# A change to a kernel

A Trainium2 kernel in raw Bass. Each change is traced through the code before it is run; then its result is given, and at the end why.

## The inputs

From the reference program:

~~~python
kernel_name = 'mk_gnn_ffn_d1_gnn_r8_1ae234'
~~~

The reference program's inputs, by name, type and shape:

~~~text
x: float32 [6250, 512]
src: int32 [100000]
dst: int32 [100000]
edge_attr_8: float32 [100000, 8]
L0_gnn_Wq: float32 [512, 512]
L0_gnn_bq: float32 [512]
L0_gnn_Wk: float32 [512, 512]
L0_gnn_bk: float32 [512]
L0_gnn_Wv: float32 [512, 512]
L0_gnn_bv: float32 [512]
L0_gnn_Wo: float32 [512, 512]
L0_gnn_bo: float32 [512]
L0_ffn_Wa: float32 [3, 160, 160]
L0_ffn_ba: float32 [3, 160]
L0_ffn_Ws: float32 [3, 160, 160]
L0_ffn_bs: float32 [3, 160]
~~~

## The kernel

This version passes the check below. Parts that the changes do not touch are left out, as marked.

~~~python
import concourse.bass as bass
from concourse import mybir
from contextlib import ExitStack
class Queue:
    def __init__(self, eng):
        self.eng, self.reached = eng, {}
    def wait_ge(self, sem, value):
        if value > self.reached.get(sem.name, 0):
            self.eng.wait_ge(sem, value)
            self.reached[sem.name] = value
def build(nc, x, src, dst, attr, wq, bq, wk, bk, wv, bv, wo, bo, waT, ba, wsT, bs, out):
    f32, i32 = mybir.dt.float32, mybir.dt.int32
    bf16, u16 = mybir.dt.bfloat16, mybir.dt.uint16
    ALU, ACT, AX = mybir.AluOpType, mybir.ActivationFunctionType, mybir.AxisListType
    N, E, D = 6250, 100000, 512
    W = 49
    TS = 782
    T = 832
    NB = T // 16
# ... lines 20 to 26 left out
    NCH = (TS + 7) // 8
    chn = [min(8, TS - 8 * c) for c in range(NCH)]
    NR = 8
# ... lines 30 to 33 left out
    with ctx:
# ... lines 35 to 38 left out
        def sem(name):
            return ctx.enter_context(nc.semaphore(name))
# ... lines 41 to 46 left out
        loTd = dram("lo_rows", (TS * 128,), bf16)
        srcTd = dram("src_rows", (TS * 128,), u16)
        loSd = dram("lo_sorted", (T * 128,), bf16)
        sfd = dram("seg_flags", (T * 128,), bf16)
        widd = dram("tile_window", (896,), i32)
        endd = dram("tile_ends", (2 * 896,), f32)
        R1 = sb("R1", [128, W * YW], f32)
        R2 = sb("R2", [128, T * REC], f32)
# ... lines 55 to 57 left out
        iotaF = sb("iotaF", [128, 128], f32)
# ... lines 59 to 62 left out
        widr = sb("widr", [8, T], i32)
# ... lines 64 to 68 left out
        PS = ctx.enter_context(nc.psum_tensor("banks", [128, 8 * 512], f32))
        BK = [PS[:, 512 * i:512 * i + 512] for i in range(8)]
        def carve(base, start=0):
# ... lines 72 to 79 left out
        def bcast_last(ap, n, m):
            return ap.rearrange("p (t a) -> p t a", a=1).broadcast_to([128, n, m])
# ... lines 82 to 85 left out
        low = a(128)
# ... lines 87 to 89 left out
        Bs = a(1536, bf16)
        ar = carve(R2)
        Bt = ar(3 * 48, bf16).rearrange("p (r n) -> p r n", r=3)
# ... lines 93 to 97 left out
        srcF = a(TS)
        hiF = a(TS)
# ... lines 100 to 102 left out
        ioX = tI[:, 0:128].bitcast(bf16).rearrange("p (g n r) -> p g n r", g=1, r=2)
# ... lines 104 to 121 left out
        Abf = [(a2 if i < 6 else ab)(8 * 128, bf16).rearrange("p (g n r) -> p g n r", n=128, r=2) for i in range(NR)]
        Bbf = [(a2 if i < 6 else ab)(8 * W, bf16).rearrange("p (g n r) -> p g n r", n=W, r=2) for i in range(NR)]
# ... lines 124 to 127 left out
        rank = a2(2 * 8).rearrange("p (a t) -> p a t", a=2)
# ... lines 129 to 131 left out
        scr = [a2(128) for _ in range(2)]
# ... lines 133 to 136 left out
        rowsS = [ar(1024, u16) for _ in range(3)]
        rowsL = [rowR[:, i // 2, 1024 * (i % 2):1024 * (i % 2) + 1024] for i in range(4)]
# ... lines 139 to 146 left out
        sInc = ar(W)
        z0 = ar(W)
        wI = ar(7).bitcast(i32)
        wF = ar(7)
        wC = ar(7 * W).rearrange("p (c n) -> p c n", n=W)
        HB = (0, 7)
        GK = (1, 2, 6)
        s_iota = sem("s_iota")
        s_cv = sem("s_cv")
        s_v = sem("s_v")
        s_z = sem("s_z")
        s_src, s_dst, s_def, s_attr, s_wqkv = sem("s_src"), sem("s_dst"), sem("s_def"), sem("s_attr"), sem("s_wqkv")
        s_edge = sem("s_edge")
        s_bias = sem("s_bias")
# ... lines 161 to 167 stand in the diff
        s_st = sems("s_st", 3)
        s_htot, s_hcopy = sem("s_htot"), sem("s_hcopy")
        s_wid, s_widr = sem("s_wid"), sem("s_widr")
        s_rl, s_rs = sems("s_rl", 4), sems("s_rs", 3)
        s_ab, s_sh, s_at = sem("s_ab"), sem("s_sh"), sem("s_at")
# ... lines 173 to 182 stand in the diff
            unit_s[c, 0] = first
            first += 1
            if c % 8 < 7:
                unit_s[c, 1] = first
                first += 1
# ... lines 188 to 193 stand in the diff
        L = R3[:, 0:T * 8].rearrange("p (b t h) -> p b t h", h=8, t=16)
        recS = R2[:, :].rearrange("p (b t r) -> p b t r", t=16, r=REC)
        recT = R2[:, :].rearrange("p (t r) -> p t r", r=REC)
        cw = carve(small, 1792)
        Wp = [cw(320, bf16) for _ in range(3)]
        Wr = cw(320)
# ... lines 200 to 218 left out
        ZB = c5(2 * 180).rearrange("p (k n) -> p k n", k=2)
# ... lines 220 to 233 left out
        VR = 16
# ... lines 235 to 238 left out
        EZ = c5(248)
        Yall = R1[:, :].rearrange("p (w n) -> p w n", n=YW)
        YB = [PS[:, 0:1024], PS[:, 1024:2048], PS[:, 2048:3072]]
# ... lines 242 to 269 left out
        s_bo, s_xb = s_bl, s_bv
# ... lines 271 to 283 left out
        def _(e):
# ... lines 285 to 293 left out
            q.wait_ge(s_iota, 3)
# ... lines 295 to 297 left out
            for n, w_ in enumerate((wq, wk, wv)):
                e.dma_start(W3[n], w_.rearrange("(c p) n -> p c n", p=128)).then_inc(s_wqkv, 16)
            q.wait_ge(s_trv, 14)
            for st, dd in ((stl, loTd), (stu, srcTd)):
                e.dma_start(dd[0:768 * 128].rearrange("(c p n) -> p c n", p=128, n=128), st[:, 0:6, :]).then_inc(s_rows, 16)
                e.dma_start(dd[768 * 128:TS * 128].rearrange("(p n) -> p n", n=128), st[0:14, 6, :]).then_inc(s_rows, 16)
# ... lines 304 to 307 left out
            def unit(u):
                if u >= UNITS:
                    return
                w, part = pv_unit(u)
                if part == 0:
                    if w + 3 < W:
                        load_x(w + 3)
                    return
                m = part - 1
                i = 3 * w + m
                n = rows_of[w]
                q.wait_ge(s_stv, i + 1)
                if m == 2:
                    q.wait_ge(s_cv, 10)
                e.dma_start(OUTS[m][128 * w:128 * w + n, :], stg[m][0:n, :]).then_inc(s_st[i % 3], 16)
            q.wait_ge(s_bias, 1)
            for w in range(3):
                load_x(w)
            for i, b_ in enumerate((bq, bk, bv)):
                e.dma_start(Bf[0:32, 16 * i:16 * i + 16], b_.rearrange("(p n) -> p n", n=16)).then_inc(s_bl, 16)
# ... lines 328 to 333 stand in the diff
            for pi_, (wT, bb) in enumerate(((waT, ba), (wsT, bs))):
                for k_, r_ in enumerate((0, 1, 35, 36)):
                    wload(W0[k_:k_ + 1, 128 * pi_:128 * pi_ + 128], wT[0, r_:r_ + 1, 0:128])
                    wload(W0[k_:k_ + 1, 256 + 32 * pi_:288 + 32 * pi_], wT[0, r_:r_ + 1, 128:160])
                W1 = (W1a, W1s)[pi_]
                wload(W1[:, 0:128], wT[1, 0:128, 0:128])
                wload(W1[:, 128 + 32 * pi_:160 + 32 * pi_], wT[1, 0:128, 128:160])
                wload(W1b[32 * pi_:32 * pi_ + 32, 128 * pi_:128 * pi_ + 128], wT[1, 128:160, 0:128])
                wload(W1b[32 * pi_:32 * pi_ + 32, 256 + 32 * pi_:288 + 32 * pi_], wT[1, 128:160, 128:160])
                wload(W2t[:, 4 * pi_ + 2 * pi_:4 * pi_ + 2 * pi_ + 2], wT[2, 0:128, 100:102])
                wload(W2t[32 * pi_:32 * pi_ + 32, 8 + 2 * pi_:10 + 2 * pi_], wT[2, 128:160, 100:102])
                for l in range(2):
# ... lines 346 to 380 stand in the diff
            for c in range(NCH - 4, NCH):
                q.wait_ge(s_sc[c % 4], sc_at[c])
            q.wait_ge(s_pj, 3 * W)
            q.wait_ge(s_stv, 3 * W)
            q.wait_ge(s_ridx, NCH)
            q.wait_ge(s_rank, TS)
# ... lines 387 to 391 left out
            def rows2(b_):
                e.dma_start(rowR[:, b_ % 2, :], loSd[2048 * b_:2048 * b_ + 2048]
                            .rearrange("(a n) -> a n", a=1).broadcast_to([128, 2048])).then_inc(s_r[b_ % 2], 16)
            def flags(b_):
                e.dma_start(sfr[b_ % 2][:, 0:128], sfd[2048 * b_:2048 * b_ + 2048].rearrange("(t a n) -> t a n", a=1, n=128)
                            .broadcast_to([16, 8, 128])).then_inc(s_sf[b_ % 2], 16)
            q.wait_ge(s_ss, 64)
            q.wait_ge(s_at, 2 * NCH)
# ... lines 400 to 405 left out
            for k in range(2):
                e.dma_start(endk[:, k, 0:6], ends[:, k, 0:6], allow_slow_non_contiguous=True).then_inc(s_lfe, 16)
                e.dma_start(endk[0:64, k, 6:7], ends[0:64, k, 6:7], allow_slow_non_contiguous=True).then_inc(s_lfe, 16)
            q.wait_ge(s_lfe, 64)
            e.dma_start(tAB[0:8, :, :], endd.rearrange("(a k t) -> a k t", a=1, k=2)[:, :, 0:T].broadcast_to([8, 2, T])).then_inc(s_lfe, 16)
# ... lines 411 to 432 left out
            e.dma_start(boB, bo.rearrange("(a n) -> a n", a=1).broadcast_to([128, 512])).then_inc(s_bo, 16)
# ... lines 434 to 455 left out
        def _(e):
            q = Queue(e)
            e.iota(iotaI, pattern=[[1, 128]], base=0, channel_multiplier=0).then_inc(s_iota, 1)
            e.iota(pI, pattern=[[0, 1]], base=0, channel_multiplier=1).then_inc(s_iota, 1)
            e.memset(R2[:, TAIL * 8:TS * 8], 0.0).then_inc(s_iota, 1)
# ... lines 461 to 474 stand in the diff
                q.wait_ge(s_def, 16)
                q.wait_ge(s_ridx, c + 1)
                for j in range(chn[c]):
                    e.indirect_dma_start(recd, bass.IndirectOffsetOnAxis(ap=ridx[:, c % 4, j:j + 1], axis=0), rec[:, 8 * c + j, :], None).then_inc(s_sc[c % 4], 16)
            q.wait_ge(s_loS, 2)
# ... lines 480 to 496 left out
            def f_xs(w):
                n = rows_of[w]
                q.wait_ge(s_xn, w + 1)
                e.tensor_tensor(xr[w % XR][0:n, :], xr[w % XR][0:n, :], xn[w % 4][0:n, :], ALU.add).then_inc(s_xs, 1)
            def f_xb(w):
# ... lines 502 to 504 left out
                e.tensor_tensor(xr[w % XR][0:n, :], xr[w % XR][0:n, :], boB[0:n, :], ALU.add).then_inc(s_xb, 1)
# ... lines 506 to 513 left out
        def _(e):
            q = Queue(e)
            def unit(u):
                if u >= UNITS:
                    return
                w, part = pv_unit(u)
                if part == 0:
                    if w + 1 < W:
                        ln_root(w + 1)
                    n = rows_of[w]
                    q.wait_ge(s_pt, w + 1)
                    q.wait_ge(s_pj, 3 * (w - 2) + 3)
                    e.copy(xT[w % 2][:, :, 0:n], BK[3][:, :].rearrange("p (c n) -> p c n", c=4)[:, :, 0:n]).then_inc(s_xT, 1)
                    return
                m = part - 1
                n = rows_of[w]
                i = 3 * w + m
                bank = BK[4 + i % 2]
                to, of = stg[m][0:n, :], bank[0:n, :]
                if m == 2:
                    to, of = stV[0:n, :, 0:64], of.rearrange("p (h d) -> p h d", d=64)
                q.wait_ge(s_pj, i + 1)
                q.wait_ge(s_st[i % 3], 16 * (i // 3))
                e.activation(to, of, ACT.Copy, scale=0.125 if m == 0 else 1.0).then_inc(s_stv, 1)
# ... lines 538 to 542 left out
            for c in range(NCH + AHEAD):
                if c == 9:
                    q.wait_ge(s_attr, 48)
                    e.copy(rec[:, :, 0:8], at8.rearrange("p (t h) -> p t h", h=8)).then_inc(s_bias, 1)
                if c == 32:
                    ln_root(0)
                if c < NCH and c % 6 == 2:
                    n = chn[c]
                    q.wait_ge(s_edge, 4)
                    q.wait_ge(s_cv, 9)
                    q.wait_ge(s_hist, c - NR + 1)
                    for j in range(n):
                        e.activation(Abf[c % NR][:, j // 2, :, j % 2], iotaF[:, :], ACT.Abs, bias=nlo0[:, 8 * c + j:8 * c + j + 1]).then_inc(s_habs, 1)
                    nabs += n
                    q.wait_ge(s_habs, nabs)
                    e.activation(Abf[c % NR][:, 0:n // 2, :, :], Abf[c % NR][:, 0:n // 2, :, :], ACT.Relu, bias=one1[:, 0:1], scale=-1.0).then_inc(s_ha, 1)
                if c - AHEAD in unit_h:
                    unit(unit_h[c - AHEAD])
            def s_at_of(c):
                n = chn[c]
                q.wait_ge(s_rl[c % 4], 16 * (c // 4 + 1))
                q.wait_ge(s_sg, c - 2)
                e.activation(AT[c % 3][:, 0:n, :], rowsL[c % 4][:, 0:128 * n].rearrange("p (t n) -> p t n", n=128),
                             ACT.Abs, bias=npidx[:, 0:1]).then_inc(s_at, 1)
                q.wait_ge(s_at, 2 * c + 1)
                e.activation(AT[c % 3][:, 0:n, :], AT[c % 3][:, 0:n, :], ACT.Relu, bias=one1[:, 0:1], scale=-1.0).then_inc(s_at, 1)
            s_at_of(0)
            s_at_of(1)
            for c in range(NCH):
                if c + 2 < NCH:
                    s_at_of(c + 2)
                for k in range(2):
                    if (c, k) in unit_s:
                        unit(unit_s[c, k])
            q.wait_ge(s_pj, 3 * W)
            q.wait_ge(s_psel, NCH)
            q.wait_ge(s_rank, TS)
# ... lines 580 to 635 left out
            def p2_pva(t):
# ... lines 637 to 639 left out
                for h in range(HA2, 8):
                    ins = e.activation(heads(Vr[t % VR], h, h + 1), heads(Vr[t % VR], h, h + 1), ACT.Copy, scale=ph[:, h:h + 1])
# ... lines 642 to 659 left out
            def f_FT(g):
                FB = BK[3].bitcast(bf16)
                for i, w in enumerate(pair(g)):
# ... lines 663 to 668 left out
                    ins = e.copy(o, v)
                ins.then_inc(s_FT, 1)
            def f_h1r(g):
                C = 256 * len(pair(g))
                for k_, m_ in enumerate((128, 128, 64)):
                    q.wait_ge(s_h1, 3 * g + k_ + 1)
                    q.wait_ge(s_h2, 3 * g)
                    e.activation(h1[k_][0:m_, 0:C], BK[4 + k_][0:m_, 0:C], ACT.Relu, bias=b01[0:m_, k_:k_ + 1]).then_inc(s_h1r, 1)
            def f_h2r(g, k_):
                C = 256 * len(pair(g))
                m_ = 64 if k_ == 2 else 128
                q.wait_ge(s_h2, 3 * g + k_ + 1)
                q.wait_ge(s_h3, g)
                e.activation(h2[k_][0:m_, 0:C], BK[4 + k_][0:m_, 0:C], ACT.Relu, bias=b01[0:m_, 3 + k_:4 + k_]).then_inc(s_h2r, 1)
# ... lines 683 to 712 left out
        def _(e):
# ... lines 714 to 717 left out
            q.wait_ge(s_iota, 1)
            e.tensor_copy(iotaF[:, :], iotaI).then_inc(s_cv, 1)
            q.wait_ge(s_iota, 2)
            e.tensor_copy(pidx[:, :], pI).then_inc(s_cv, 1)
            q.wait_ge(s_cv, 2)
            e.tensor_scalar(ident[:, :], iotaF[:, :], pidx[:, 0:1], None, ALU.is_equal).then_inc(s_cv, 1)
            e.tensor_scalar(low, iotaF[:, :], pidx[:, 0:1], None, ALU.is_lt).then_inc(s_cv, 1)
            e.tensor_scalar(upp, iotaF[:, :], pidx[:, 0:1], None, ALU.is_gt).then_inc(s_cv, 1)
            e.memset(onesf, 1.0).then_inc(s_cv, 1)
            e.memset(ones[:, :], 1.0).then_inc(s_cv, 1)
            e.tensor_scalar(npidx[:, :], pidx[:, 0:1], -1.0, None, ALU.mult).then_inc(s_cv, 1)
            e.memset(one1[:, :], 1.0).then_inc(s_cv, 1)
# ... lines 730 to 732 left out
            e.tensor_copy(srcF, srcI).then_inc(s_v, 1)
# ... lines 734 to 736 left out
            e.tensor_copy(hiF, tI).then_inc(s_edge, 1)
            q.wait_ge(s_edge, 1)
            e.scalar_tensor_tensor(rec[:, :, 8:9].rearrange("p t a -> p (t a)"), hiF, -128.0, srcF, ALU.mult, ALU.add).then_inc(s_edge, 1)
            e.memset(inv[:, 0:TAIL], 0.0).then_inc(s_v, 1)
            e.tensor_scalar(GB[:, 0, :], iotaF[:, 0:W], 128.0 * T, None, ALU.add).then_inc(s_v, 1)
            e.tensor_scalar(GB[:, 1, :], iotaF[:, W:2 * W], 128.0 * T, None, ALU.add).then_inc(s_v, 1)
            nv += 3
            q.wait_ge(s_v, nv)
            e.scalar_tensor_tensor(inv[:, TAIL:TS], hiF[:, TAIL:TS], 48.5, GB[:, 0:2, :].rearrange("p a n -> p (a n)")[:, 0:TS - TAIL],
                                   ALU.is_gt, ALU.mult).then_inc(s_edge, 1)
            q.wait_ge(s_edge, 2)
            e.tensor_scalar(nlo0, rec[:, :, 8:9].rearrange("p t a -> p (t a)"), -1.0, None, ALU.mult).then_inc(s_edge, 1)
            e.tensor_copy(lo16, rec[:, :, 8:9].rearrange("p t a -> p (t a)")).then_inc(s_edge, 1)
            e.tensor_copy(hi16, hiF).then_inc(s_edge, 1)
            e.tensor_copy(ioX, iotaF[:, :].rearrange("p (g n r) -> p g n r", g=1, r=1).broadcast_to([128, 1, 128, 2])).then_inc(s_edge, 1)
            q.wait_ge(s_dst, 48)
            e.tensor_copy(rec[:, :, 9:10].bitcast(i32), dstI.rearrange("p (t a) -> p t a", a=1)).then_inc(s_edge, 1)
# ... lines 754 to 758 left out
            def ln_stats(w):
# ... lines 760 to 765 left out
                e.tensor_scalar(rs[0:n, k, 0:1], mv[0:n, k, 1:2], 1e-5, None, ALU.add).then_inc(s_ln, 1)
            def ln_out(w):
                nonlocal nv
# ... lines 769 to 773 left out
                e.tensor_scalar(xt[0:n, :], xt[0:n, :], mv[0:n, k, 0:1], rs[0:n, k, 0:1], ALU.subtract, ALU.mult).then_inc(s_lnd, 1)
            def unit(u):
                if u >= UNITS:
                    return
                w, part = pv_unit(u)
                if part == 0 and w + 1 < W:
                    ln_stats(w + 1)
                if part == 1 and w + 1 < W:
                    ln_out(w + 1)
            def split_bias():
                e.tensor_copy(Bt[0:32, 0, :], Bf[0:32, :]).then_inc(s_bv, 1)
                q.wait_ge(s_bv, 1)
                e.tensor_tensor(Br[0:32, :], Bf[0:32, :], Bt[0:32, 0, :], ALU.subtract).then_inc(s_bv, 1)
                q.wait_ge(s_bv, 2)
# ... lines 788 to 818 stand in the diff
            nv += 1
            q.wait_ge(s_htot, 2)
            e.tensor_scalar(sC, BK[1][:, 64:64 + W], 127.0, None, ALU.add).then_inc(s_v, 1)
            nv += 1
            q.wait_ge(s_v, nv)
# ... lines 824 to 832 left out
            e.tensor_tensor_scan(sInc, z0, sTf, 0.0, ALU.add, ALU.add).then_inc(s_v, 1)
            nv += 1
            q.wait_ge(s_v, nv)
            e.tensor_tensor(sC, sInc, sTf, ALU.subtract).then_inc(s_v, 1)
            nv += 1
            q.wait_ge(s_v, nv)
            e.scalar_tensor_tensor(Cs[2][:, :, 8], sC, 128.0, BK[1][:, 0:W], ALU.mult, ALU.add).then_inc(s_hcopy, 1)
            e.memset(keep9, 1.0).then_inc(s_v, 1)
            nv += 1
            q.wait_ge(s_v, nv)
# ... lines 843 to 865 stand in the diff
                bank = BK[HB[c % 2]][:, 0:W * 9]
                b3 = bank.rearrange("p (n t) -> p n t", t=9)
                q.wait_ge(s_sh, c + 1)
                q.wait_ge(s_scan, c)
                q.wait_ge(s_hcopy, 2)
                e.tensor_copy(b3[:, :, 0], Cs[(c - 1) % 3][:, :, 8]).then_inc(s_carry, 1)
                q.wait_ge(s_carry, c + 1)
                if n < 8:
                    e.memset(b3[:, :, n + 1:9], 0.0).then_inc(s_v, 1)
                    nv += 1
                    q.wait_ge(s_v, nv)
                q.wait_ge(s_v, k9)
# ... lines 878 to 890 stand in the diff
                if i == 0:
                    q.wait_ge(s_sg, c + 1)
# ... lines 893 to 899 stand in the diff
                elif i == 2:
                    q.wait_ge(s_psel, c + 1)
                    q.wait_ge(s_rank, rank_at[c])
                    q.wait_ge(s_ridx, c)
                    e.tensor_tensor(pf, psel[:, k, 0:n], rank[:, k, 0:n], ALU.add).then_inc(s_place, 1)
                elif i == 3:
                    q.wait_ge(s_place, 7 * c + 2)
                    e.tensor_copy(pi, pf).then_inc(s_place, 1)
                elif i == 4:
                    q.wait_ge(s_place, 7 * c + 3)
                    e.tensor_scalar(pi, pi, 7, None, ALU.logical_shift_right).then_inc(s_place, 1)
                elif i == 5:
                    q.wait_ge(s_place, 7 * c + 4)
                    e.tensor_copy(af, pi).then_inc(s_place, 1)
                elif i == 6:
                    q.wait_ge(s_place, 7 * c + 5)
                    e.scalar_tensor_tensor(bf_, af, -128.0, pf, ALU.mult, ALU.add).then_inc(s_place, 1)
                elif i == 7:
                    q.wait_ge(s_place, 7 * c + 6)
                    e.tensor_tensor(av, af, inv[:, 8 * c:8 * c + n], ALU.add).then_inc(s_place, 1)
                else:
                    q.wait_ge(s_place, 7 * c + 7)
# ... lines 922 to 943 stand in the diff
            q.wait_ge(s_stv, 3 * W)
            q.wait_ge(s_ridx, NCH)
            q.wait_ge(s_rank, TS)
            for i in range(3):
                q.wait_ge(s_st[i], 16 * W)
# ... lines 949 to 957 left out
            for i in range(3):
# ... lines 959 to 961 left out
                e.tensor_copy(sel[i][0:4, i, :, :], ident[0:4, 0:4].rearrange("p (a f) -> p a f", a=1).broadcast_to([4, 3, 4])).then_inc(s_wb, 1)
# ... lines 963 to 970 left out
            for c, n in enumerate(tn):
# ... lines 972 to 976 left out
                e.tensor_tensor(sfb[0:n, c, 1:128], loT[0:n, c, 1:128], loT[0:n, c, 0:127], ALU.is_equal).then_inc(s_v, 1)
# ... lines 978 to 981 left out
                e.tensor_scalar(sfb[0:n, c, :], sfb[0:n, c, :], -1.0, BIG, ALU.add, ALU.mult).then_inc(s_sfb, 1)
            win = wins(e, "dw")
            def p1_pr(i):
                q.wait_ge(s_q1, 2 * i + 2)
                q.wait_ge(s_k[i % (KR // 2)], 32 * (i // (KR // 2) + 1))
                e.tensor_tensor(Kr[i % (KR // 2)], QB[i % 3], Kr[i % (KR // 2)], ALU.mult).then_inc(s_pr, 1)
            def p1_rd(i):
# ... lines 989 to 992 left out
                e.tensor_reduce(flat(Lr[k][:, 2 * (i % 8):2 * (i % 8) + 2, :]), Kr[i % (KR // 2)].rearrange("p (h d) -> p h d", d=64), AX.X, ALU.add).then_inc(s_rd, 1)
            def p1_lb(b_):
                q.wait_ge(s_rd, 8 * b_ + 8)
                q.wait_ge(s_L, 1)
                e.tensor_tensor(flat(L[:, b_, :, :]), flat(L[:, b_, :, :]), flat(Lr[b_ % 2]), ALU.add).then_inc(s_lb, 1)
            def p1_fwd(b_):
# ... lines 999 to 1002 left out
                e.tensor_tensor_scan(ZB[:, 0, b_:b_ + 128][:, ::-1], sfr[b_ % 2][:, 0:128], BK[7][:, 0:128],
                                     -BIG, ALU.add, ALU.max).then_inc(s_fs, 1)
            def p1_back(b_):
                q.wait_ge(s_fs, b_ + 1)
                q.wait_ge(s_idb, 3)
                e.tensor_tensor_scan(ZB[:, 1, b_:b_ + 128][:, ::-1], sfr[b_ % 2][:, 1:129][:, ::-1], ZB[:, 0, b_:b_ + 128],
                                     -BIG, ALU.add, ALU.max).then_inc(s_ms, 1)
            def tile_flags(i):
                lf, ll = tAB[0:8, 0, :], tAB[0:8, 1, :]
                if i == 0:
                    q.wait_ge(s_lfe, 80)
                    q.wait_ge(s_widr, 32)
                    e.tensor_tensor(alone[0:8, :], lf, ll, ALU.is_equal).then_inc(s_flag, 1)
                elif i == 1:
                    e.tensor_tensor(pens[2][0:8, 1:T], widr[:, 1:T], widr[:, 0:T - 1], ALU.is_equal).then_inc(s_flag, 1)
                elif i == 2:
                    e.tensor_tensor(cont[0:8, 1:T], lf[:, 1:T], ll[:, 0:T - 1], ALU.is_equal).then_inc(s_flag, 1)
                elif i == 3:
                    q.wait_ge(s_flag, 3)
                    e.tensor_tensor(cont[0:8, 1:T], cont[0:8, 1:T], pens[2][0:8, 1:T], ALU.mult).then_inc(s_flag, 1)
                elif i == 4:
                    q.wait_ge(s_flag, 4)
                    e.tensor_tensor(pens[1][0:8, 1:T], cont[0:8, 1:T], alone[0:8, 0:T - 1], ALU.mult).then_inc(s_flag, 1)
                elif i == 5:
                    e.tensor_tensor(pens[2][0:8, 0:T - 1], cont[0:8, 1:T], alone[0:8, 1:T], ALU.mult).then_inc(s_flag, 1)
                elif i == 6:
                    e.tensor_scalar(pens[0][0:8, 1:T], cont[0:8, 1:T], -1.0, BIG, ALU.add, ALU.mult).then_inc(s_flag, 1)
# ... lines 1030 to 1033 left out
                elif i == 8:
                    q.wait_ge(s_flag, 9)
                    e.tensor_scalar(pens[1][0:8, :], pens[1][0:8, :], -1.0, BIG, ALU.add, ALU.mult).then_inc(s_flag, 1)
                else:
                    e.tensor_scalar(pens[2][0:8, :], pens[2][0:8, :], -1.0, BIG, ALU.add, ALU.mult).then_inc(s_flag, 1)
# ... lines 1039 to 1058 left out
            def p2_ohT(h_):
# ... lines 1060 to 1064 left out
                e.tensor_scalar(ohTb[i], rowR[:, b_ % 2, 1024 * i:1024 * i + 1024].rearrange("p (t n) -> p t n", n=128),
                                pidx[:, 0:1], None, ALU.is_equal).then_inc(s_oT, 1)
# ... lines 1067 to 1177 left out
            def f_feats(ws):
# ... lines 1179 to 1238 left out
                for w in ws:
                    n, s, xo, fv, fr, fb, frb, Gs = views(w)
                    q.wait_ge(s_fl, at_(9, w))
                    e.tensor_tensor(s[0:n, 117:118], s[0:n, 115:116], s[0:n, 116:117], ALU.add).then_inc(s_fl, 1)
                for w in ws:
                    n, s, xo, fv, fr, fb, frb, Gs = views(w)
                    q.wait_ge(s_fl, at_(10, w))
                    e.tensor_scalar(s[0:n, 118:119], s[0:n, 117:118], 2.0, None, ALU.mult).then_inc(s_gates, 1)
# ... lines 1247 to 1263 left out
            def f_posts(g):
                nonlocal nfz
# ... lines 1266 to 1271 left out
                for i, w in enumerate(ws):
# ... lines 1273 to 1275 left out
                    e.tensor_tensor(r4, BK[7][0:n, 8 * i:8 * i + 8].rearrange("p (q c) -> p q c", q=2),
                                    b2r[0:n, :].rearrange("p (a c) -> p a c", a=1).broadcast_to([n, 2, 4]), ALU.add).then_inc(s_fz, 1)
                for i, w in enumerate(ws):
                    n, s, r4 = views(i, w)
                    q.wait_ge(s_fz, base + i + 1)
                    e.tensor_scalar(r4[:, :, 2:4], r4[:, :, 2:4], s[0:n, 116:117], None, ALU.mult).then_inc(s_fz, 1)
                for i, w in enumerate(ws):
                    n, s, r4 = views(i, w)
                    q.wait_ge(s_fz, base + m + i + 1)
                    e.scalar_tensor_tensor(r4[:, :, 0:2], r4[:, :, 0:2], s[0:n, 115:116], r4[:, :, 2:4], ALU.mult, ALU.add).then_inc(s_fz, 1)
                for i, w in enumerate(ws):
# ... lines 1287 to 1289 left out
                for i, w in enumerate(ws):
                    n, s, r4 = views(i, w)
                    q.wait_ge(s_fz, base + 3 * m + i + 1)
                    e.tensor_scalar(r4[:, :, 0:2], r4[:, :, 0:2], 12582912.0, 12582912.0, ALU.add, ALU.subtract).then_inc(s_fz, 1)
                for h_ in range(2):
                    for i, w in enumerate(ws):
                        n, s, r4 = views(i, w)
                        q.wait_ge(s_fz, base + 4 * m + i + 1)
                        e.tensor_scalar(s[0:n, 16 * h_:16 * h_ + 16], iotaF[0:n, 0:16], r4[:, h_, 0:1], s[0:n, 118:119],
                                        ALU.is_equal, ALU.mult).then_inc(s_fz, 1)
                for i, w in enumerate(ws):
                    n, s, r4 = views(i, w)
                    e.tensor_scalar(s[0:n, 32:33], r4[:, 1, 1:2], 0.5, s[0:n, 117:118], ALU.is_gt, ALU.mult).then_inc(s_fz, 1)
                nfz = base + 8 * m
                for i, w in enumerate(ws):
# ... lines 1305 to 1308 left out
                    e.tensor_tensor(xx[0:n, 128:161], xx[0:n, 128:161], s[0:n, 0:33], ALU.add).then_inc(s_res, 1)
# ... lines 1310 to 1331 left out
        def _(e):
            q = Queue(e)
            for c in range(7):
                n = min(128, TS - 128 * c)
                q.wait_ge(s_edge, 2)
                q.wait_ge(s_cv, 3)
                q.wait_ge(s_trv, 2 * (c - 2) + 2)
                e.transpose(BK[c % 2][0:n, 0:128], loF[:, 128 * c:128 * c + n], ident[:, :]).then_inc(s_tr, 1)
                e.transpose(BK[c % 2][0:n, 128:256], srcF[:, 128 * c:128 * c + n], ident[:, :]).then_inc(s_tr, 1)
            def unit(u):
                if u >= UNITS:
                    return
                w, part = pv_unit(u)
                n = rows_of[w]
                if part == 0:
                    q.wait_ge(s_lnd, w + 1)
                    q.wait_ge(s_xT, w)
                    for c in range(4):
                        ins = e.transpose(BK[3][:, 128 * c:128 * c + n], xin[w % 3][0:n, 128 * c:128 * c + 128], ident[0:n, 0:n])
                    ins.then_inc(s_pt, 1)
                    return
                m = part - 1
                i = 3 * w + m
                bank = BK[4 + i % 2]
                q.wait_ge(s_xT, w + 1)
                q.wait_ge(s_wqkv, 48)
                q.wait_ge(s_stv, i - 1)
                for c in range(4):
                    e.matmul(bank[0:n, :], xT[w % 2][:, c, 0:n], W3[m][:, c, :], start=(c == 0), stop=False)
                q.wait_ge(s_cv, 7)
                q.wait_ge(s_brow, 9 * 16)
                e.matmul(bank[0:n, :], ones[0:3, 0:n], Bs[0:3, 512 * m:512 * m + 512], start=False, stop=True).then_inc(s_pj, 1)
            q.wait_ge(s_trv, 14)
# ... lines 1365 to 1371 stand in the diff
                ins.then_inc(s_hist, 1)
                if k_ in unit_h:
                    unit(unit_h[k_])
            q.wait_ge(s_hcopy, 1)
            e.matmul(BK[1][:, 0:W], upp, sHt, start=True, stop=True).then_inc(s_htot, 1)
            e.matmul(BK[1][:, 64:64 + W], onesf, sHt, start=True, stop=True).then_inc(s_htot, 1)
            def s_sh_of(c):
                n = chn[c]
                q.wait_ge(s_ab, 2 * c + 2)
# ... lines 1381 to 1393 stand in the diff
            s_sh_of(0)
            s_sh_of(1)
            s_g_of(0)
            for c in range(NCH):
                if c + 2 < NCH:
                    s_sh_of(c + 2)
                unit(unit_s[c, 0])
                if c + 1 < NCH:
                    s_g_of(c + 1)
                if (c, 1) in unit_s:
                    unit(unit_s[c, 1])
            q.wait_ge(s_stv, 3 * W)
            q.wait_ge(s_psel, NCH)
# ... lines 1407 to 1413 left out
            for c, n in enumerate(tn):
                e.transpose(BK[c][0:n, 0:128], loS[:, 128 * c:128 * c + n], ident[:, :]).then_inc(s_lot, 1)
            win = wins(e, "pw")
            def p1_q(t):
                if t % 16 == 0:
                    e.reg_load(win, widr[0:1, t:t + 16])
# ... lines 1420 to 1430 left out
            q.wait_ge(s_widr, 32)
# ... lines 1432 to 1443 left out
            for k in range(2):
                for t in range(16):
                    ins = e.matmul(PS[0:8, 1024 * k + 64 * t:1024 * k + 64 * t + NB], ident[:, 8 * t:8 * t + 8], ZB[:, k, 0:NB], start=True, stop=True)
                ins.then_inc(s_zm, 1)
            q.wait_ge(s_z0, 4)
            q.wait_ge(s_car, 2)
            for t in range(16):
                ins = e.matmul(BK[4][:, 0:2 * NB], EZ[0:8, 120 - 8 * t:248 - 8 * t], tAB[0:8, :, :].rearrange("p k (b t) -> p k b t", t=16)[:, :, :, t],
                               start=(t == 0), stop=(t == 15))
            ins.then_inc(s_zm, 1)
# ... lines 1454 to 1456 left out
            def p2_oh(h_):
# ... lines 1458 to 1461 left out
                for j in range(8):
                    ins = e.transpose(bank[:, 128 * j:128 * j + 128], ohTb[h_ % 2][:, j, :], identb)
                ins.then_inc(s_tv, 1)
            def p2_yt(t):
# ... lines 1466 to 1471 left out
                for i in range(2):
                    ins = e.matmul(YB[t % 3][:, 512 * i:512 * i + 260], o, Vr[t % VR][:, 260 * i:260 * i + 260], start=True, stop=True)
                ins.then_inc(s_yt, 1)
# ... lines 1475 to 1486 left out
            def f_yT(w, c0=0, c1=4):
# ... lines 1488 to 1490 left out
                for c in range(c0, c1):
                    ins = e.transpose(BK[0][:, 128 * c:128 * c + n], yn[k][0:n, 128 * c:128 * c + 128], ident[0:n, 0:n])
                if c1 == 4:
                    ins.then_inc(s_ft, 1)
            def f_wo(w, c0=0, c1=4):
# ... lines 1496 to 1499 left out
                for c in range(c0, c1):
                    ins = e.matmul(BK[1 + k][0:n, :], yT[w % 4][:, c, 0:n], WoS[:, c, :], start=(c == 0), stop=(c == 3))
                if c1 == 4:
                    ins.then_inc(s_fo, 1)
            def f_fq(g):
                FB = BK[3].bitcast(bf16)
                ws = pair(g)
                for i, w in enumerate(ws):
# ... lines 1508 to 1510 left out
                    for h_ in range(2):
                        ins = e.transpose(FB[0:36, 256 * i + 128 * h_:256 * i + 128 * h_ + n], parts_of(w)[0:n, 36 * h_:36 * h_ + 36], identb[0:n, 0:n])
                ins.then_inc(s_fq, 1)
            def f_h1(g, k_):
                C = 256 * len(pair(g))
# ... lines 1516 to 1519 left out
            def f_h2(g, k_):
                C = 256 * len(pair(g))
# ... lines 1522 to 1526 left out
                for i, (lw, hi_, kk) in enumerate(terms):
                    ins = e.matmul(BK[4 + k_][0:m_, 0:C], lw, h1[hi_][0:kk, 0:C], start=(i == 0), stop=(i == len(terms) - 1))
                ins.then_inc(s_h2, 1)
            def f_out(g, parts=(0, 1, 2, 3)):
                ws = pair(g)
                for i, w in enumerate(ws):
                    n = rows_of[w]
                    for h_ in range(2):
# ... lines 1535 to 1539 left out
                        for k_, kk in enumerate((128, 128, 64)):
                            ins = e.matmul(BK[7][0:n, 8 * i + 4 * h_:8 * i + 4 * h_ + 4], h2[k_][0:kk, c0:c0 + n],
# ... lines 1542 to 1611 left out
~~~

## The check

Each version is built for the chip and then run in the instruction-level simulator with its race detector on. The run must end, and the outputs must be finite and agree with the reference within bounds. A version can fail by a data race, a semaphore race, a deadlock, NaN or inf, wrong values, a read of memory that it has not written, or a refusal by the build. The simulator fills memory that was never written with NaN and refuses most reads of bytes that still belong to an earlier tile.

## Change 1, to the kernel above

~~~diff
--- before.py
+++ after.py
@@ -161,7 +161,7 @@
         s_tr, s_trv, s_rows = sem("s_tr"), sem("s_trv"), sem("s_rows")
         s_fwz, s_fw = sem("s_fwz"), sem("s_fw")
         s_bl, s_bv, s_brow = sem("s_bl"), sem("s_bv"), sem("s_brow")
-        s_hv, s_habs, s_ha, s_hp, s_hist = sem("s_hv"), sem("s_habs"), sem("s_ha"), sem("s_hp"), sem("s_hist")
+        s_hv, s_habs, s_ha, s_hist = sem("s_hv"), sem("s_habs"), sem("s_ha"), sem("s_hist")
         s_x = sems("s_xin", 3)
         s_ln, s_lnq, s_lnd = sem("s_ln"), sem("s_lnq"), sem("s_lnd")
         s_pt, s_xT, s_pj, s_stv = sem("s_pt"), sem("s_xT"), sem("s_pj"), sem("s_stv")
@@ -173,10 +173,9 @@
         s_carry, s_scan, s_sg, s_rank = sem("s_carry"), sem("s_scan"), sem("s_sg"), sem("s_rank")
         s_place, s_psel, s_ridx = sem("s_place"), sem("s_psel"), sem("s_ridx")
         s_sc = sems("s_sc", 4)
-        hv_at = [sum((i % 6 != 2) + (i % 10 != 1) for i in range(c + 1)) for c in range(NCH)]
+        hv_at = [sum((i % 6 != 2) + 1 for i in range(c + 1)) for c in range(NCH)]
         ha_at = [sum(i % 6 == 2 for i in range(c + 1)) for c in range(NCH)]
-        hp_at = [sum(i % 10 == 1 for i in range(c + 1)) for c in range(NCH)]
-        unit_h = {k: i for i, k in enumerate(range(32, NCH, 4))}
+        unit_h = {k: i for i, k in enumerate(range(36, NCH - 10, 4))}
         first = len(unit_h)
         unit_s = {}
         for c in range(NCH):
@@ -188,6 +187,8 @@
         assert first >= UNITS
         sc_at = [16 * sum(chn[i] for i in range(c % 4, c + 1, 4)) for c in range(NCH)]
         rank_at = [sum(chn[:c + 1]) for c in range(NCH)]
+        def slot(c):
+            return (c + NCH) % NR
         def pv_unit(u):
             return divmod(u, 4)
         Qall = R1[:, 0:W * 512].rearrange("p (w n) -> p w n", n=512)
@@ -328,6 +329,25 @@
             q.wait_ge(s_iota, 5)
             e.dma_start(recd[0:128 * T, :].rearrange("(p a n) r -> p a (n r)", p=128, n=32),
                         defT.rearrange("p (a n) -> p a n", a=1).broadcast_to([128, T // 32, 32 * REC])).then_inc(s_def, 16)
+            q.wait_ge(s_bv, 4)
+            for i in range(3):
+                for j in range(3):
+                    e.dma_start(Bs[i:i + 1, 512 * j:512 * j + 512].rearrange("a (p n) -> a p n", n=16),
+                                Bt[0:32, i, 16 * j:16 * j + 16]).then_inc(s_brow, 16)
+            def s_rows_of(c):
+                n = chn[c]
+                q.wait_ge(s_rows, 64)
+                q.wait_ge(s_def, 16)
+                q.wait_ge(s_at, 2 * (c - 3))
+                e.dma_start(rowsL[c % 4][:, 0:128 * n], loTd[1024 * c:1024 * c + 128 * n]
+                            .rearrange("(a n) -> a n", a=1).broadcast_to([128, 128 * n])).then_inc(s_rl[c % 4], 16)
+                if c >= 3:
+                    q.wait_ge(s_rank, rank_at[c - 3])
+                e.dma_start(rowsS[c % 3][:, 0:128 * n], srcTd[1024 * c:1024 * c + 128 * n]
+                            .rearrange("(a n) -> a n", a=1).broadcast_to([128, 128 * n])).then_inc(s_rs[c % 3], 16)
+            s_rows_of(0)
+            s_rows_of(1)
+            s_rows_of(2)
             q.wait_ge(s_fwz, 6)
             def wload(to, of):
                 e.dma_start(to, of, allow_slow_non_contiguous=True).then_inc(s_fw, 16)
@@ -346,35 +366,18 @@
                     wload(b01[:, 3 * l + pi_:3 * l + pi_ + 1], bb[l, 0:128].rearrange("(p a) -> p a", a=1))
                     wload(b01[32 * pi_:32 * pi_ + 32, 3 * l + 2:3 * l + 3], bb[l, 128:160].rearrange("(p a) -> p a", a=1))
                 wload(b2r[:, 2 * pi_:2 * pi_ + 2], bb[2:3, 100:102].broadcast_to([128, 2]))
-            q.wait_ge(s_bv, 4)
-            for i in range(3):
-                for j in range(3):
-                    e.dma_start(Bs[i:i + 1, 512 * j:512 * j + 512].rearrange("a (p n) -> a p n", n=16),
-                                Bt[0:32, i, 16 * j:16 * j + 16]).then_inc(s_brow, 16)
             for k_ in range(NCH):
                 if k_ in unit_h:
                     unit(unit_h[k_])
-            q.wait_ge(s_wid, 1)
-            e.dma_start(widd.rearrange("(c p) -> p c", p=128), wI, allow_slow_non_contiguous=True).then_inc(s_widr, 16)
-            q.wait_ge(s_widr, 16)
-            e.dma_start(widr[:, :], widd[0:T].rearrange("(a t) -> a t", a=1).broadcast_to([8, T])).then_inc(s_widr, 16)
-            def s_rows_of(c):
-                n = chn[c]
-                q.wait_ge(s_rows, 64)
-                q.wait_ge(s_def, 16)
-                q.wait_ge(s_at, 2 * (c - 3))
-                e.dma_start(rowsL[c % 4][:, 0:128 * n], loTd[1024 * c:1024 * c + 128 * n]
-                            .rearrange("(a n) -> a n", a=1).broadcast_to([128, 128 * n])).then_inc(s_rl[c % 4], 16)
-                if c >= 3:
-                    q.wait_ge(s_rank, rank_at[c - 3])
-                e.dma_start(rowsS[c % 3][:, 0:128 * n], srcTd[1024 * c:1024 * c + 128 * n]
-                            .rearrange("(a n) -> a n", a=1).broadcast_to([128, 128 * n])).then_inc(s_rs[c % 3], 16)
-            s_rows_of(0)
-            s_rows_of(1)
-            s_rows_of(2)
             for c in range(NCH):
                 if c + 3 < NCH:
                     s_rows_of(c + 3)
+                if c == 4:
+                    q.wait_ge(s_wid, 1)
+                    e.dma_start(widd.rearrange("(c p) -> p c", p=128), wI, allow_slow_non_contiguous=True).then_inc(s_widr, 16)
+                if c == 8:
+                    q.wait_ge(s_widr, 16)
+                    e.dma_start(widr[:, :], widd[0:T].rearrange("(a t) -> a t", a=1).broadcast_to([8, T])).then_inc(s_widr, 16)
                 for k in range(2):
                     if (c, k) in unit_s:
                         unit(unit_s[c, k])
@@ -461,14 +464,7 @@
             e.memset(defT, 0.0).then_inc(s_iota, 1)
             q.wait_ge(s_iota, 4)
             e.memset(defT.rearrange("p (t r) -> p t r", r=REC)[:, :, 8:9], -1.0).then_inc(s_iota, 1)
-            for c in range(1, NCH, 10):
-                n = chn[c]
-                q.wait_ge(s_edge, 1)
-                q.wait_ge(s_cv, 1)
-                q.wait_ge(s_hist, c - NR + 1)
-                for j in range(n):
-                    ins = e.tensor_scalar(Bbf[c % NR][:, j // 2, :, j % 2], iotaF[:, 0:W], hiF[:, 8 * c + j:8 * c + j + 1], None, ALU.is_equal)
-                ins.then_inc(s_hp, 1)
+            q.wait_ge(s_bias, 1)
             e.iota(wI, pattern=[[128, 7]], base=0, channel_multiplier=1).then_inc(s_iota, 1)
             for c in range(NCH):
                 q.wait_ge(s_bias, 1)
@@ -788,31 +784,49 @@
                 e.tensor_copy(Bt[0:32, 1, :], Br[0:32, :]).then_inc(s_bv, 1)
                 q.wait_ge(s_bv, 3)
                 e.tensor_tensor(Bt[0:32, 2, :], Br[0:32, :], Bt[0:32, 1, :], ALU.subtract).then_inc(s_bv, 1)
-            def build_A(c, sm_):
+            def build_A(c, k, sm_):
                 g = chn[c] // 2
                 lo_c = lo16[:, 8 * c:8 * c + 2 * g].rearrange("p (g a r) -> p g a r", a=1, r=2).broadcast_to([128, g, 128, 2])
-                e.tensor_tensor(Abf[c % NR][:, 0:g, :, :], lo_c, ioX.broadcast_to([128, g, 128, 2]), ALU.is_equal).then_inc(sm_, 1)
-            def build_B(c, sm_):
+                e.tensor_tensor(Abf[k][:, 0:g, :, :], lo_c, ioX.broadcast_to([128, g, 128, 2]), ALU.is_equal).then_inc(sm_, 1)
+            def build_B(c, k, sm_):
                 g = chn[c] // 2
                 hi_c = hi16[:, 8 * c:8 * c + 2 * g].rearrange("p (g a r) -> p g a r", a=1, r=2).broadcast_to([128, g, W, 2])
-                e.tensor_tensor(Bbf[c % NR][:, 0:g, :, :], hi_c, ioX[:, :, 0:W, :].broadcast_to([128, g, W, 2]), ALU.is_equal).then_inc(sm_, 1)
+                e.tensor_tensor(Bbf[k][:, 0:g, :, :], hi_c, ioX[:, :, 0:W, :].broadcast_to([128, g, W, 2]), ALU.is_equal).then_inc(sm_, 1)
             for c in range(NCH + AHEAD):
                 if c == 12:
                     e.memset(stV[:, :, 64:65], 1.0).then_inc(s_cv, 1)
+                if c == 26:
+                    q.wait_ge(s_bl, 48)
+                    split_bias()
                 if c == 32:
                     ln_stats(0)
                     ln_out(0)
-                    q.wait_ge(s_bl, 48)
-                    split_bias()
                 if c < NCH:
                     q.wait_ge(s_hist, c - NR + 1)
                     q.wait_ge(s_edge, 7)
                     if c % 6 != 2:
-                        build_A(c, s_hv)
-                    if c % 10 != 1:
-                        build_B(c, s_hv)
+                        build_A(c, c % NR, s_hv)
+                    build_B(c, c % NR, s_hv)
                 if c - AHEAD in unit_h:
                     unit(unit_h[c - AHEAD])
+            def s_ab_of(c):
+                q.wait_ge(s_sh, c - NR + 1)
+                q.wait_ge(s_psel, c - NR + 1)
+                q.wait_ge(s_hist, min(NCH, NCH + c - NR + 1))
+                build_A(c, slot(c), s_ab)
+                build_B(c, slot(c), s_ab)
+            def s_rank_of(c, j):
+                t = 8 * c + j
+                q.wait_ge(s_rs[c % 3], 16 * (c // 3 + 1))
+                q.wait_ge(s_place, 7 * (c - 2) + 2)
+                q.wait_ge(s_rank, t - 1)
+                e.scalar_tensor_tensor(scr[j % 2], rowsS[c % 3][:, 128 * j:128 * j + 128], srcF[:, t:t + 1], low,
+                                       ALU.is_equal, ALU.mult, accum_out=rank[:, c % 2, j:j + 1]).then_inc(s_rank, 1)
+            s_ab_of(0)
+            s_ab_of(1)
+            for j in range(chn[0]):
+                s_rank_of(0, j)
+            s_ab_of(2)
             q.wait_ge(s_hist, NCH)
             e.tensor_copy(sHt, BK[0][:, 0:W]).then_inc(s_hcopy, 1)
             e.memset(z0, 0.0).then_inc(s_v, 1)
@@ -843,23 +857,20 @@
             e.memset(keep9[:, :, 0:1], 0.0).then_inc(s_v, 1)
             nv += 1
             k9 = nv
-            q.wait_ge(s_iota, 6)
-            e.tensor_copy(wF, wI).then_inc(s_v, 1)
-            nv += 1
-            q.wait_ge(s_v, nv)
-            e.tensor_tensor(wC, sInc.rearrange("p (a n) -> p a n", a=1).broadcast_to([128, 7, W]),
-                            bcast_last(wF, 7, W), ALU.is_le).then_inc(s_v, 1)
-            nv += 1
-            q.wait_ge(s_v, nv)
-            e.tensor_reduce(wF, wC, AX.X, ALU.add).then_inc(s_v, 1)
-            nv += 1
-            q.wait_ge(s_v, nv)
-            e.tensor_scalar(wI, wF, 48.0, None, ALU.min).then_inc(s_wid, 1)
-            def s_ab_of(c):
-                q.wait_ge(s_sh, c - NR + 1)
-                q.wait_ge(s_psel, c - NR + 1)
-                build_A(c, s_ab)
-                build_B(c, s_ab)
+            def tile_windows():
+                nonlocal nv
+                q.wait_ge(s_iota, 6)
+                e.tensor_copy(wF, wI).then_inc(s_v, 1)
+                nv += 1
+                q.wait_ge(s_v, nv)
+                e.tensor_tensor(wC, sInc.rearrange("p (a n) -> p a n", a=1).broadcast_to([128, 7, W]),
+                                bcast_last(wF, 7, W), ALU.is_le).then_inc(s_v, 1)
+                nv += 1
+                q.wait_ge(s_v, nv)
+                e.tensor_reduce(wF, wC, AX.X, ALU.add).then_inc(s_v, 1)
+                nv += 1
+                q.wait_ge(s_v, nv)
+                e.tensor_scalar(wI, wF, 48.0, None, ALU.min).then_inc(s_wid, 1)
             def s_scan_of(c):
                 nonlocal nv
                 n = chn[c]
@@ -878,13 +889,6 @@
                 q.wait_ge(s_sg, c - 2)
                 e.tensor_tensor_scan(Cs[c % 3].rearrange("p n t -> p (n t)"), keep9.rearrange("p n t -> p (n t)"), bank, 0.0,
                                      ALU.mult, ALU.add).then_inc(s_scan, 1)
-            def s_rank_of(c, j):
-                t = 8 * c + j
-                q.wait_ge(s_rs[c % 3], 16 * (c // 3 + 1))
-                q.wait_ge(s_place, 7 * (c - 2) + 2)
-                q.wait_ge(s_rank, t - 1)
-                e.scalar_tensor_tensor(scr[j % 2], rowsS[c % 3][:, 128 * j:128 * j + 128], srcF[:, t:t + 1], low,
-                                       ALU.is_equal, ALU.mult, accum_out=rank[:, c % 2, j:j + 1]).then_inc(s_rank, 1)
             def place(c, i):
                 n, k = chn[c], c % 2
                 pf, pi, af, bf_, av = sm[0][:, 0:n], sm[1].bitcast(i32)[:, 0:n], sm[2][:, 0:n], sm[3][:, 0:n], sm[4][:, 0:n]
@@ -893,7 +897,7 @@
                     q.wait_ge(s_psel, c)
                     e.tensor_tensor(GB[:, 0:n, :].rearrange("p (g r) n -> p g r n", r=2),
                                     BK[GK[c % 3]][:, 0:n * W].rearrange("p (g r n) -> p g r n", n=W, r=2),
-                                    Bbf[c % NR][:, 0:n // 2, :, :].rearrange("p g n r -> p g r n"), ALU.mult).then_inc(s_place, 1)
+                                    Bbf[slot(c)][:, 0:n // 2, :, :].rearrange("p g n r -> p g r n"), ALU.mult).then_inc(s_place, 1)
                 elif i == 1:
                     q.wait_ge(s_place, 7 * c + 1)
                     e.tensor_reduce(psel[:, k, 0:n], GB[:, 0:n, :], AX.X, ALU.add).then_inc(s_psel, 1)
@@ -922,22 +926,24 @@
                     if c >= 4:
                         q.wait_ge(s_sc[c % 4], sc_at[c - 4])
                     e.scalar_tensor_tensor(ridx[:, c % 4, 0:n], bf_, float(T), av, ALU.mult, ALU.add).then_inc(s_ridx, 1)
-            s_ab_of(0)
-            s_ab_of(1)
             s_scan_of(0)
-            s_ab_of(2)
+            tile_windows()
             for c in range(NCH + 1):
                 if c + 3 < NCH:
                     s_ab_of(c + 3)
                 if c + 1 < NCH:
                     s_scan_of(c + 1)
-                if c < NCH:
+                if 1 <= c < NCH:
                     unit(unit_s[c, 0])
                 for j in range(9):
-                    if c >= 1:
+                    if c == 0:
+                        place(0, j)
+                    if c >= 2:
                         place(c - 1, j)
-                    if c < NCH and j < chn[c]:
+                    if 1 <= c < NCH and j < chn[c]:
                         s_rank_of(c, j)
+                if c == 0:
+                    unit(unit_s[c, 0])
                 if (c, 1) in unit_s:
                     unit(unit_s[c, 1])
             q.wait_ge(s_pj, 3 * W)
@@ -1365,7 +1371,6 @@
             for k_ in range(NCH):
                 q.wait_ge(s_hv, hv_at[k_])
                 q.wait_ge(s_ha, ha_at[k_])
-                q.wait_ge(s_hp, hp_at[k_])
                 for j in range(chn[k_]):
                     ins = e.matmul(BK[0][:, 0:W], Abf[k_ % NR][:, j // 2, :, j % 2], Bbf[k_ % NR][:, j // 2, :, j % 2],
                                    start=(k_ == 0 and j == 0), stop=(k_ == NCH - 1 and j == chn[k_] - 1))
@@ -1381,13 +1386,13 @@
                 q.wait_ge(s_scan, c - 1)
                 for j in range(n):
                     ins = e.matmul(BK[HB[c % 2]][:, 0:W * 9].rearrange("p (n t) -> p n t", t=9)[:, :, j + 1],
-                                   Abf[c % NR][:, j // 2, :, j % 2], Bbf[c % NR][:, j // 2, :, j % 2], start=True, stop=True)
+                                   Abf[slot(c)][:, j // 2, :, j % 2], Bbf[slot(c)][:, j // 2, :, j % 2], start=True, stop=True)
                 ins.then_inc(s_sh, 1)
             def s_g_of(c):
                 q.wait_ge(s_at, 2 * c + 2)
                 q.wait_ge(s_scan, c + 1)
                 q.wait_ge(s_psel, c - 2)
-                q.wait_ge(s_wid, 1)
+                q.wait_ge(s_hcopy, 2)
                 for j in range(chn[c]):
                     ins = e.matmul(BK[GK[c % 3]][:, j * W:(j + 1) * W], AT[c % 3][:, j, :], Cs[c % 3][:, :, j], start=True, stop=True)
                 ins.then_inc(s_sg, 1)
~~~

### Trace

**Step 1. The diff, in order.**
- Semaphore `s_hp` goes. `hv_at` counts one B build for every chunk; `hp_at` goes. `unit_h` becomes `range(36, NCH - 10, 4)`.
- `slot(c) = (c + NCH) % NR` is added.
- Sync queue: the nine `Bs` DMAs and `s_rows_of(0..2)` move ahead of the weight loads. The `widd` and `widr` DMAs move into the chunk loop at c == 4 and c == 8.
- GpSimd: the histogram B builds go, and `iota(wI)` now follows `s_bias`.
- Vector: `build_A` and `build_B` take a slot; `split_bias` moves to c == 26; `s_ab_of(0..2)` and rank chunk 0 precede `wait_ge(s_hist, NCH)`; `tile_windows` follows `s_scan_of(0)`; `place(0, ·)` runs in trip 0.
- PE: the `s_hp` wait goes, `s_sh_of` reads `slot(c)`, and `s_g_of` waits `s_hcopy` 2 instead of `s_wid` 1.

**Step 2. Counts and the assertion.** NCH = 789 // 8 = 98, and `chn[97]` = 6. `unit_h` has keys 36..84, so 13 units. `unit_s` adds 98 + 86 = 184 (c % 8 == 7 happens 12 times). That makes 197. With four parts for each of 49 windows, 196 are needed, so `assert first >= UNITS` holds by one; index 196 returns at `if u >= UNITS`.

**Step 3. `s_hv`.** Chunk 0: A and B, 2. Chunk 1: 4. Chunk 2: B only, 5, and `hv_at[2]` = 2+2+1 = 5. The A for chunk 2 comes from ScalarE under `s_ha`. The former GpSimd chunks (1, 11, ...) are now built by the unconditional `build_B(c, c % NR, s_hv)`. The counts agree.

**Step 4. Is a slot overwritten while the histogram reads it?** 98 % 8 = 2, so `slot(0)` = 2, last held by chunk 90. `s_ab_of(0)` waits `s_hist` for min(98, 91) = 91, so chunk 90 is finished. `s_ab_of(1)`: slot 3, chunk 91, wait 92. `s_ab_of(2)`: slot 4, chunk 92, wait 93. Chunk 92 is also a ScalarE chunk (92 % 6 == 2); its A write precedes `s_ha`, PE's read and that `s_hist` value. No overlap.
Middle trip: `s_ab_of(8)` uses slot 2 again and waits `s_sh` 1 and `s_psel` 1. The first closes PE's reads of chunk 0, the second follows `place(0, 0)`, which reads `Bbf[slot(0)]`. Last: `s_ab_of(97)` uses slot 3, shared with chunk 89, and waits 90 on both. Both readers were renamed to `slot(c)`.

**Step 5. Early rank.** `s_rank_of(0, j)` waits `s_rs[0]` for 16. The sync queue issues that DMA after `s_bv` 4, `s_rows` 64 and `s_def` 16. `s_bv` 4 comes from `split_bias` at vector c == 26, four increments by the printed and numbered waits. That needs `s_bl` 48, which sync issues earlier, after `s_bias` 1, which ScalarE gives at c == 9. No arrow returns to the later sync entries. PE's first projection, at k = 40, waits `s_brow` 144; those DMAs now precede even the weight loads.

**Step 6. Bytes under the early row loads.** `rowsS`, `Bt` and `wI` come from `carve(R2)`. The attribute data copied at ScalarE c == 9 may lie in the same range; its declaration is left out. The sync queue has passed `s_bias` 1 before these DMAs, and GpSimd now waits `s_bias` 1 before `iota(wI)`. `rowsL` is in `rowR`, whose base is left out; the printed waits `s_def` 16 and `s_rows` 64 cover the default source and the staged rows. Whether another histogram-only buffer sits there cannot be read from the printed lines.

**Step 7. Removed GpSimd waits.** They were `s_edge` 1, `s_cv` 1 and the `s_hist` waits, for reads of `hiF` and `iotaF` that no longer exist there. Could `wI` be written while earlier vector reads of R2 run? `s_bias` follows ScalarE c == 8, which waits `s_hist` 1, which follows the first vector builds, after all edge setup. Closed by that chain. `s_iota` still reaches 6 only with the `wI` iota, the value `tile_windows` waits for.

**Step 8. `s_g_of` without `s_wid`.** Does `s_g_of(0)` overwrite BK[1] while vector reads totals? Those reads are `sC` from columns 64 on and the `scalar_tensor_tensor` that gives the second `s_hcopy`. PE waits for that value, and for `s_scan` 1. `tile_windows` reads only `sInc`, `wI`, `wF` and `wC`, in SBUF, so PE may run beside it. Bank 1 is free.

**Step 9. `tile_windows`.** `k9 = nv` is fixed earlier; the three `s_v` increments match three `nv += 1` and each dependent operation waits. `s_scan_of(97)` later adds one more after them. `nonlocal nv` is present. Consistent.

**Step 10. Vector trips, looking for a cycle.** Trip 0: ab 3, scan 1 (needs `s_sh` 2), then `place(0, 0..8)`. `place(0, 0)` needs `s_sg` 1. PE issues sh 0, sh 1, g 0 before its loop; g 0 needs `s_at` 2, from `rowsL[0]` already issued. `place(0, 2)` needs `s_rank` 8, already made. The units come after.
Trip 1: scan 2 needs `s_sh` 3 from PE trip 0; rank 1 runs, no place. Trip 2: scan 3 needs `s_sh` 4, PE trip 1, issued before g 2; `place(1, ·)` and rank 2. `rank[:, 0, ·]` is rewritten after `s_place` 2, set by `place(0, 2)`. Trip 98: `place(97, ·)` with n = 6. Every chunk is placed once, in order.

**Step 11. Sync order against the rest.** Sync trip 0 issues rows 3 after `s_rank` 8. Trip 1 needs `s_rank` 16, from vector trip 1, whose rank 1 uses `rowsS[1]`, already loaded. Could `s_wid` at c == 4 block? Vector sets it before trip 0. At c == 8, `s_widr` 16 is the `widd` store's own completion, so the dependent DRAM read waits as the Trainium skill's DMA page requires. Stores run two trips ahead of the ScalarE unit that reuses each stage, so no ring forms.

**Step 12. Weighing.** No count, slot or wait fails. The riskiest new accesses are the vector's slot writes before the histogram ends, closed by `q.wait_ge(s_hist, min(NCH, NCH + c - NR + 1))`, and the early `rowsL` and `rowsS` loads, closed as far as visible by `s_def`, `s_rows`, `s_bias` and `s_bv`. The hidden base of `rowR` leaves some doubt. The forecast is that the version passes.

Verdict before the run: it passes the check (chance of passing: 84 in 100).

### Result

The version passed the check. It also gave the right result on a Trainium2 chip.

## Why change 1 passed

A near version failed with a data race:

~~~text
RaceCondition: Single-core race (core 0)
WRITE(R2) without proper synchronization with prior op WRITE(R2) which is Pool instruction #11, but this WRITE is only synchronized with Pool instructions through #8. The current op is SDMA packets on HWDGE queue of SP (qSPDynamicHW) engines 0,1,2,3,4,5,6,7,8,9,10,11,12,13,14,15 (#6 on engine 0).
Prior Instruction I-1578 :  PL Iota out=[dt.int32@R2_set+3534:[[8320, 128], [1, 7]]] pattern=[[128, 7]] base=0 channel_multiplier=1  update:S[s_iota]++1
[cut]
~~~

From that version to this one:

~~~diff
--- before.py
+++ after.py
@@ -465,4 +465,5 @@
             q.wait_ge(s_iota, 4)
             e.memset(defT.rearrange("p (t r) -> p t r", r=REC)[:, :, 8:9], -1.0).then_inc(s_iota, 1)
+            q.wait_ge(s_bias, 1)
             e.iota(wI, pattern=[[128, 7]], base=0, channel_multiplier=1).then_inc(s_iota, 1)
             for c in range(NCH):
~~~

The easiest place to break was the GpSimd write of `wI`. Before the change, `e.iota(wI, ...)` followed the GpSimd histogram loop, whose last trip (c = 91) waited for `s_hist` 84. By then ScalarE had passed its c == 9 copy of the attributes, because the histogram needs ScalarE's later A builds. Deleting that loop removed this incidental guard. `q.wait_ge(s_bias, 1)` replaces it: ScalarE waits `s_attr` 48, copies `at8` into `rec`, and only then increments `s_bias`.

The near version lacks exactly that line. The message shows Pool instruction #11, the iota at `R2_set+3534` with 7 elements per partition, unordered with a write to R2 by SP-queue DMA that was synchronized with Pool only through #8. The message as printed names R2 but not which columns of it the DMA writes. It is likely the attribute load. The declaration of `at8` is left out, but its 8 values per tile and `e.memset(R2[:, TAIL * 8:TS * 8], 0.0)` suggest that it starts at R2's column 0, which would cover columns 3534 to 3540. The rule comes from the code and the message: two writes to the same bytes from two different queues need a semaphore path, and two queues have none by themselves.

The trace in hindsight. The forecast was right. Step 6 comes nearest to the deciding fact: the attribute data "may lie in the same range", with GpSimd waiting `s_bias` 1 before the iota. It rested on a left-out declaration. Step 7 is false where it says the removed waits were "for reads of `hiF` and `iotaF`": the `s_hist` waits guarded the rewriting of `Bbf` slots and, up to 84, also held back `wI`. Its question covered only vector reads, while the near run failed on a DMA write. Step 12 names the slot writes and row loads as riskiest, not this iota. The other counts hold when recounted: 197 units, slots 2, 3 and 4, histogram waits 91, 92 and 93. The pass settles the doubt over the base of `rowR` for this version.

To carry over. When a loop is deleted from an engine's queue, take each instruction that followed it, find which waits in the loop also delayed that write, and check that a remaining wait orders it after the DMA load and the last reader of any buffer carved from the same memory.
